# A change to a kernel

A Trainium2 kernel in raw Bass. Each change is traced through the code before it is run; then its result is given, and at the end why.

## The inputs

From the reference program:

~~~python
kernel_name = 'mk_gnn_resnorm_d4_gnn_r32_227a7b'
~~~

The reference program's inputs, by name, type and shape:

~~~text
x: float32 [3125, 64]
src: int32 [103125]
dst: int32 [103125]
edge_attr_64: float32 [103125, 64]
edge_type_4: int32 [103125]
edge_weight: float32 [103125]
L0_gnn_W_Q: float32 [2, 4, 8, 64, 8]
L0_gnn_W_K: float32 [2, 4, 8, 64, 8]
L0_gnn_W_V: float32 [2, 4, 8, 64, 8]
L0_gnn_W_concat: float32 [2, 4, 64, 64]
L0_gnn_sem_w: float32 [2, 64]
L0_gnn_sem_b: float32 [2]
L0_gnn_W_self: float32 [2, 64, 64]
L0_gnn_ln_g: float32 [2, 64]
L0_gnn_ln_b: float32 [2, 64]
L1_gnn_weight: float32 [64, 64]
L1_gnn_bias: float32 [64]
L2_gnn_M_W: float32 [64, 128]
L2_gnn_M_b: float32 [64]
L2_gnn_U_W: float32 [64, 128]
L2_gnn_U_b: float32 [64]
L3_gnn_W1: float32 [64, 64]
L3_gnn_a_src1: float32 [64]
L3_gnn_a_dst1: float32 [64]
L3_gnn_b1: float32 [64]
L3_gnn_W2: float32 [64, 64]
L3_gnn_a_src2: float32 [64]
L3_gnn_a_dst2: float32 [64]
L3_gnn_b2: float32 [64]
~~~

## The kernel

This version passes the check below. Parts that the changes do not touch are left out, as marked.

~~~python
from contextlib import ExitStack
import concourse.bass as bass
from concourse import mybir
P = 128
N = 3125
NB = -(-N // P)
NPAD = NB * P
LAST = N - (NB - 1) * P
E = 103125
C = 64
R = 4
H = 8
D = C // H
EC = 808
HALF = 4
DEPTH = 4
TURN = DEPTH * HALF
ETURN = 2 * HALF
PAIR = 2
PAIRS = (E - NB) // (PAIR * P) + NB
NC = -(-PAIRS * PAIR // TURN) * TURN
TURNS = NC // TURN
CP = NC + TURN
NPK = CP // HALF
ROWS = P * CP
META = 8
ROWW = C + META
(M_REL, M_SRC, M_DLO, M_TYPE, M_WEIGHT, M_SROW, M_SLO, M_SPARE) = range(META)
NOWHERE = 1 << 20
NOBODY = 200.0
SROWW = C + 1
TW = 2 * C
GW = C + 2
UC = C * 0 + 73
BANK = 512
BIG = 1.0e30
assert P * EC >= E and EC % ETURN == 0 and NPAD >= N
F32 = mybir.dt.float32
BF16 = mybir.dt.bfloat16
I32 = mybir.dt.int32
# ... lines 41 to 43 left out
IN_RANGE = "worked out on the chip from 25 blocks, so it is below that"
def psum_column(b):
    return b // 7 * BANK + b % 7 * UC
class Stage:
# ... lines 48 to 52 left out
    def __exit__(self, *a):
        said = self.ctx.__exit__(*a)
        if self.sems and a[0] is None:
            self.nc.clear_and_free_semaphores(self.sems)
            self.nc.all_engine_barrier()
        return said
    def sb(self, name, shape, dt=F32):
        return self.ctx.enter_context(self.nc.sbuf_tensor(f"{self.name}_{name}", shape, dt))
    def ps(self, name, shape, dt=F32):
        return self.ctx.enter_context(self.nc.psum_tensor(f"{self.name}_ps_{name}", shape, dt))
    def sem(self, name):
        self.sems.append(self.nc.alloc_semaphore(f"{self.name}_sem_{name}"))
        return self.sems[-1]
    def block(self):
        return self.ctx.enter_context(self.nc.Block())
def chain(engine, sem):
    count = [0]
    def link(instruction):
        count[0] += 1
        instruction.then_inc(sem, 1)
        engine.wait_ge(sem, count[0])
    return link
def wide(ap, n):
    return ap.unsqueeze(len(ap.shape)).to_broadcast([*ap.shape, n])
def load_constants(nc, g, src):
    with Stage(nc, "load") as s:
        loaded = s.sem("loaded")
        block = s.block()
        @block.sync
        def _(sp):
            n = 0
            for to, of in src:
                sp.dma_start(to, of).then_inc(loaded, 16)
                n += 16
            sp.wait_ge(loaded, n)
        @block.vector
        def _(dve):
            nc.vector.memset(g.ones[:, :], 1.0)
            nc.vector.memset(g.zeros[:, :], 0.0)
            nc.vector.memset(g.fill[:, :, :], 0.0)
def fill_tables(nc, g):
    with Stage(nc, "fill") as s:
        block = s.block()
        @block.vector
        def _(dve):
            nc.vector.memset(g.fill[:, :, C + M_DLO:C + M_DLO + 1], NOBODY)
            nc.vector.memset(g.fill[:, :, C + M_SLO:C + M_SLO + 1], NOBODY)
            nc.vector.memset(g.fill[:, :, C + M_SROW:C + M_SROW + 1].bitcast(I32), NOWHERE)
            nc.vector.memset(g.sfill[:, :, 0:C], 0.0)
            nc.vector.memset(g.sfill[:, :, C:C + 1], NOBODY)
# ... lines 103 to 143 stand in the diff
            sp.dma_start(g.slots.rearrange("(p n u) w -> p n (u w)", p=P, n=n),
                         g.fill[:, :, :].rearrange("p u w -> p (u w)").unsqueeze(1)
                         .to_broadcast([P, n, TURN * ROWW])).then_inc(filled, 16)
            sp.dma_start(g.sslots.rearrange("(p n u) w -> p n (u w)", p=P, n=n),
# ... lines 148 to 241 stand in the diff
    with Stage(nc, "scatter") as s:
        chan = [s.sb(f"chan{h}", [C, HALF * P]) for h in range(2)]
        row = [s.sb(f"row{h}", [P, HALF, ROWW]) for h in range(2)]
        to = [s.sb(f"to{h}", [P, HALF], I32) for h in range(2)]
        ps = [s.ps(f"msg{h}", [P, HALF, C]) for h in range(2)]
        chan_ready = [s.sem(f"chan_ready{h}") for h in range(2)]
        msg_ready = s.sem("msg_ready")
        row_ready = s.sem("row_ready")
        scattered = [s.sem(f"scattered{h}") for h in range(2)]
        row_free = s.sem("row_free")
        opened = s.sem("opened")
        block = s.block()
        @block.sync
        def _(sp):
            sp.sem_inc(row_free, 2)
            with sp.Fori(0, EC // ETURN) as i:
                for h in range(2):
                    sp.wait_ge(msg_ready, 2 * i + h + 1)
                    sp.dma_start(chan[h][:, :], g.attr[:, bass.ds(i * (ETURN * P) + h * HALF * P, HALF * P)]
                                 ).then_inc(chan_ready[h], 16)
        @block.scalar
        def _(act):
            with act.Fori(0, EC // ETURN) as i:
                for h in range(2):
                    act.wait_ge(scattered[h], 16 * HALF * i + 16 * HALF)
                    act.sem_inc(row_free, 1)
        @block.tensor
        def _(pe):
            pe.sem_inc(msg_ready, 2)
            with pe.Fori(0, EC // ETURN) as i:
                for h in range(2):
                    pe.wait_ge(chan_ready[h], 16 * i + 16)
                    pe.wait_ge(row_ready, 2 * i + h + 1)
                    for c in range(HALF):
                        last = nc.tensor.matmul(ps[h][:, c, :], chan[h][:, c * P:(c + 1) * P], g.w_msg_edge[:, :],
                                                start=True, stop=True)
                    last.then_inc(msg_ready, 1)
        @block.vector
        def _(dve):
            dve.sem_inc(row_ready, 2)
            with dve.Fori(0, EC // ETURN) as i:
                for h in range(2):
                    k = 2 * i + h
                    at = i * ETURN + h * HALF
                    dve.wait_ge(msg_ready, k + 3)
                    dve.wait_ge(row_free, k + 1)
                    nc.vector.tensor_tensor(row[h][:, :, 0:C], ps[h][:, :, :],
                                            g.b_msg[:, :].unsqueeze(1).to_broadcast([P, HALF, C]), ALU.add)
                    nc.vector.tensor_copy(row[h][:, :, C:ROWW], g.meta0[:, bass.ds(at, HALF), :])
                    nc.vector.tensor_copy(to[h][:, :], g.row0[:, bass.ds(at, HALF)]).then_inc(row_ready, 1)
        @block.gpsimd
        def _(pool):
            with pool.Fori(0, EC // ETURN) as i:
                for h in range(2):
                    pool.wait_ge(row_ready, 2 * i + h + 3)
                    pool.sem_inc(opened, 1)
                    for c in range(HALF):
                        pool.indirect_dma_start(g.slots, bass.IndirectOffsetOnAxis(ap=to[h][:, c:c + 1], axis=0),
                                                row[h][:, c, :], None, bounds_check=ROWS - 1, oob_is_err=False
                                                ).then_inc(scattered[h], 16)
            for h in range(2):
                pool.wait_ge(scattered[h], 16 * HALF * (EC // ETURN))
def load_meta(nc, g):
    with Stage(nc, "meta") as s:
        loaded = s.sem("loaded")
        block = s.block()
        @block.sync
        def _(sp):
            rows = g.slots.rearrange("(p n) w -> p n w", p=P)
            sp.dma_start(g.meta[:, :, :], rows[:, :, C:ROWW]).then_inc(loaded, 16)
            sp.wait_ge(loaded, 16)
    with Stage(nc, "mask") as s:
        block = s.block()
        @block.vector
        def _(dve):
            for r in range(R):
                nc.vector.tensor_scalar(g.mask[:, :, r], g.meta[:, :, M_TYPE], float(r), None, ALU.is_equal)
def node_product(nc, g, name, src, width, weight, outs):
    GROUP = 5
    units = [(b, o) for b in range(GROUP) for o in outs]
    U = len(units)
    with Stage(nc, name) as s:
        rows = s.sb("rows", [P, GROUP, width])
        cols = s.sb("cols", [width, GROUP, P])
        ps_t = s.ps("t", [width, GROUP, P])
        ps = [s.ps(f"p{j}", [P, BANK]) for j in range(4)]
# ... lines 328 to 333 left out
        block = s.block()
        @block.vector
        def _(dve):
            with dve.Fori(0, NB // GROUP) as i:
                dve.wait_ge(turned, i + 1)
                nc.vector.tensor_copy(rows[:, :, :], src[:, bass.ds(i * GROUP, GROUP), :]).then_inc(rows_ready, 1)
        @block.tensor
        def _(pe):
            pe.sem_inc(turned, 1)
            with pe.Fori(0, NB // GROUP) as i:
                pe.wait_ge(rows_ready, i + 1)
                pe.wait_ge(cols_ready, i + 1)
                pe.sem_inc(opened, 1)
                for b in range(GROUP):
                    last = nc.tensor.transpose(ps_t[:, b, :], rows[:, b, :], g.ident[:, :])
                last.then_inc(turned, 1)
                pe.wait_ge(cols_ready, i + 2)
                for u, (b, (c0, c1, to)) in enumerate(units):
                    before = u - 4 if u >= 4 else max(v for v in range(U) if v % 4 == u % 4) - U if U > u else 0
                    pe.wait_ge(taken, i * U + before + 1 + U)
                    nc.tensor.matmul(ps[u % 4][:, 0:c1 - c0], cols[:, b, :], weight[:, c0:c1],
                                     start=True, stop=True).then_inc(product, 1)
        @block.scalar
        def _(act):
            act.sem_inc(cols_ready, 1)
            act.sem_inc(taken, U)
            with act.Fori(0, NB // GROUP) as i:
                act.wait_ge(turned, i + 2)
                nc.scalar.copy(cols[:, :, :], ps_t[:, :, :]).then_inc(cols_ready, 1)
                for u, (b, (c0, c1, to)) in enumerate(units):
                    act.wait_ge(product, i * U + u + 1)
                    nc.scalar.copy(to[:, bass.ds(i * GROUP + b, 1), :], ps[u % 4][:, 0:c1 - c0].unsqueeze(1)
# ... lines 366 to 371 left out
def two_blocks(nc, engine, packed, k, shift, top):
    word = engine.value_load(packed[0:1, bass.ds(k, 1)])
    return [nc.s_assert_within((word >> (shift * j)) & ((1 << shift) - 1), 0, top,
                               skip_runtime_bounds_check_because=IN_RANGE) for j in range(2)]
def relation_products(nc, g, l):
    with Stage(nc, f"rel{l}") as s:
# ... lines 378 to 383 left out
        block = s.block()
        @block.sync
        def _(sp):
            rows = g.rel_table.rearrange("(r b p) w -> r p b w", r=R, p=P)
            for r in range(R):
                sp.dma_start(rows[r], kv[:, :, r * TW:(r + 1) * TW]).then_inc(written, 16)
            sp.wait_ge(written, 16 * R)
        @block.vector
        def _(dve):
            link = chain(dve, step)
            link(nc.vector.tensor_scalar(q[:, :, :], q[:, :, :], float(D) ** -0.5, None, ALU.mult))
            split_bf16(nc, link, [g.q_split[:, j, :, :] for j in range(3)], q[:, :, :], q[:, :, :])
def relation_pass(nc, g, l):
    W = R * C + R * H
    BY_DVE = 1
    AHEAD = DEPTH - 1
    with Stage(nc, f"relpass{l}") as s:
        idx = [s.sb(f"idx{h}", [P, HALF], I32) for h in range(DEPTH)]
# ... lines 402 to 409 left out
        ps_t = [s.ps(f"t{h}", [P, HALF, 2 * P], BF16) for h in range(2)]
        ps_q = [s.ps(f"q{h}", [P, HALF, R * C]) for h in range(2)]
        ps_s = [s.ps(f"s{j}", [P, BANK]) for j in range(2)]
# ... lines 413 to 428 left out
        block = s.block()
        @block.gpsimd
        def _(pool):
            with pool.Fori(0, TURNS) as i:
                for h in range(DEPTH):
# ... lines 434 to 436 left out
                    pool.sem_inc(opened, 1)
                    for c in range(HALF):
                        pool.indirect_dma_start(row[h][:, c, :], None, g.rel_table,
                                                bass.IndirectOffsetOnAxis(ap=idx[h][:, c:c + 1], axis=0)
                                                ).then_inc(gathered[h], 16)
        @block.scalar
        def _(act):
# ... lines 444 to 446 left out
            act.sem_inc(hot_t_ready, 2)
            act.sem_inc(hot_ready, 2)
            act.sem_inc(value_ready, DEPTH)
            take(0, 0)
            take(1, 1)
            with act.Fori(0, TURNS) as i:
                for h in range(DEPTH):
# ... lines 454 to 458 left out
                    for c in range(HALF):
                        for r in range(0 if c < HALF - BY_DVE else 1, R):
                            last = nc.scalar.mul(val[p][:, c, r * C:(r + 1) * C], row[h][:, c, C:TW],
                                                 g.mask[:, bass.ds(i * TURN + h * HALF + c, 1), r])
                    last.then_inc(value_ready, 1)
# ... lines 464 to 466 left out
        def _(pe):
            def turn(h, k):
                pe.wait_ge(hot_b_ready, k + 3)
                pe.wait_ge(hot_t_ready, k + 1)
                for c in range(HALF):
                    last = nc.tensor.transpose(ps_t[h % 2][:, c, 0:P], hot_b[h][:, c, :], g.ident_b[:, :])
                last.then_inc(turned, 1)
            def query(p, k, b):
                pe.wait_ge(hot_t_ready, k + 3)
                pe.wait_ge(query_used, k + 1)
                for c in range(HALF):
                    for j in range(3):
                        last = nc.tensor.matmul(ps_q[p][:, c, :], hot_t[p][:, c, :],
                                                g.q_split[:, j, bass.ds(b[c // PAIR], 1), :].squeeze(1),
                                                start=(j == 0), stop=(j == 2))
                last.then_inc(query_ready, 1)
            pe.sem_inc(turned, 2)
            pe.sem_inc(query_ready, 2)
            pe.sem_inc(summed, 1)
            for j in range(2):
                last = nc.tensor.matmul(ps_s[j][:, :], g.zeros[:, 0:P], g.zeros[:, :], start=True, stop=True)
            last.then_inc(summed, 1)
            turn(0, 0)
            turn(1, 1)
            query(0, 0, two_blocks(nc, pe, g.blk_dst, 1, 5, NB - 1))
            with pe.Fori(0, TURNS) as i:
                for h in range(DEPTH):
# ... lines 494 to 501 left out
                    for c in range(HALF):
                        last = nc.tensor.matmul(ps_s[c // PAIR][:, 0:W], hot[p][:, c, :], val[p][:, c, :],
                                                start=(c % PAIR == 0), stop=(c % PAIR == PAIR - 1))
                    last.then_inc(summed, 1)
        @block.vector
        def _(dve):
            def hots(h, at, chunks):
                for c in chunks:
                    last = nc.vector.tensor_scalar(hot_b[h][:, c, :], g.iota_b[:, :],
                                                   g.meta[:, bass.ds(at + c, 1), M_DLO], None, ALU.is_equal)
                return last
            def stage(h, at):
                gather_idx(nc, g, idx, h, at, M_REL).then_inc(idx_ready, 1)
            def add(j, b):
                to = g.acc[:, bass.ds(b, 1), :].squeeze(1)
                return nc.vector.tensor_tensor(to, ps_s[j][:, 0:W], to, ALU.add)
            dve.sem_inc(hot_b_ready, 2)
            dve.sem_inc(query_used, 2)
# ... lines 520 to 524 left out
            with dve.Fori(0, TURNS) as i:
                for h in range(DEPTH):
# ... lines 527 to 548 left out
                    nc.vector.tensor_tensor(en_m[:, :, :].rearrange("p c (r h) -> p (c r) h", r=R),
                                            en[:, :, :].rearrange("p c (r h) -> p (c r) h", r=R),
                                            wide(g.mask[:, bass.ds(at, HALF), :].rearrange("p c r -> p (c r)"), H),
                                            ALU.mult).then_inc(masked, 1)
                    hots(ahead, at_ahead, [HALF - 2])
                    dve.wait_ge(masked, k + 1)
                    nc.vector.scalar_tensor_tensor(val[p][:, :, R * C:W], en_m[:, :, :], 0.01, en_m[:, :, :],
                                                   ALU.mult, ALU.max).then_inc(energy_ready, 1)
# ... lines 557 to 569 left out
def layer_norm(nc, g, name, y, affine=None):
    with Stage(nc, name) as s:
# ... lines 572 to 576 left out
        block = s.block()
        @block.scalar
        def _(act):
            act.wait_ge(var_ready, 1)
            nc.scalar.activation(mean[:, :], mean[:, :], ACT.Sqrt).then_inc(sd_ready, 1)
        @block.vector
        def _(dve):
# ... lines 584 to 589 left out
            nc.vector.tensor_scalar(mean[:, :], mean[:, :], 1.0 / C, 1e-5, ALU.mult, ALU.add).then_inc(var_ready, 1)
# ... lines 591 to 597 left out
def relation_nodes(nc, g, l):
    RH = R * H
    with Stage(nc, f"relnode{l}") as s:
# ... lines 601 to 603 left out
        diag = s.sb("diag", [RH, RH])
# ... lines 605 to 609 left out
        with Stage(nc, f"alpha{l}") as a:
# ... lines 611 to 624 left out
            def _(pe):
                pe.wait_ge(part_ready, 1)
                nc.tensor.transpose(ps_a[0:RH, 0:P], part[:, :], g.ident[:, :]).then_inc(turned, 1)
                pe.wait_ge(diag_ready, 1)
                nc.tensor.matmul(ps_b[:, 0:RH], g.ones[0:RH, :], diag[:, :], start=True, stop=True).then_inc(shift_ready, 1)
                pe.wait_ge(sums_ready, 1)
                nc.tensor.matmul(ps_c[:, 0:RH], g.ones[:, :], part[:, :], start=True, stop=True).then_inc(total, 1)
            @block.scalar
            def _(act):
                act.wait_ge(shifted, 1)
                nc.scalar.activation(en[:, :, :], en[:, :, :], ACT.Exp).then_inc(exps, 1)
# ... lines 636 to 670 left out
            def _(act):
                act.wait_ge(shifted, 1)
                nc.scalar.activation(score[:, :, :], score[:, :, :], ACT.Exp).then_inc(exps, 1)
                act.wait_ge(sum_ready, 1)
                nc.scalar.activation(g.own[:, :, :], g.own[:, :, :], ACT.Gelu).then_inc(gelu, 1)
# ... lines 676 to 699 left out
        block = s.block()
        @block.vector
        def _(dve):
            nc.vector.tensor_tensor(g.x[:, :, :], g.x[:, :, :], g.h[:, :, :], ALU.add)
    layer_norm(nc, g, name + "_ln", g.x)
    with Stage(nc, name + "_next") as s:
        block = s.block()
        @block.vector
        def _(dve):
            nc.vector.tensor_copy(g.h[:, :, :], g.x[:, :, :])
# ... lines 710 to 714 left out
def weigh_pass(nc, g):
    with Stage(nc, "weigh") as s:
        split = s.sb("split", [P, 3, NB, C], BF16)
        to = [s.sb(f"to{h}", [P, HALF], I32) for h in range(DEPTH)]
# ... lines 719 to 732 left out
        block = s.block()
        @block.sync
        def _(sp):
            sp.sem_inc(row_free, DEPTH)
            with sp.Fori(0, TURNS) as i:
                for h in range(DEPTH):
                    sp.wait_ge(scattered[h], 16 * HALF * i + 16 * HALF)
                    sp.sem_inc(row_free, 1)
        @block.gpsimd
        def _(pool):
            with pool.Fori(0, TURNS) as i:
                for h in range(DEPTH):
                    pool.wait_ge(row_ready, DEPTH * i + h + 3)
                    pool.sem_inc(opened, 1)
# ... lines 747 to 753 left out
        def _(act):
            act.sem_inc(hot_t_ready, 2)
            with act.Fori(0, TURNS) as i:
                for h in range(DEPTH):
                    k, p = DEPTH * i + h, h % 2
                    act.wait_ge(turned, k + 3)
                    act.wait_ge(found, k + 1)
                    nc.scalar.copy(hot_t[p][:, :, :], ps_t[p][:, :, 0:P]).then_inc(hot_t_ready, 1)
        @block.tensor
        def _(pe):
            def turn(p, k):
                pe.wait_ge(hot_b_ready, k + 1)
                pe.wait_ge(hot_t_ready, k + 1)
                for c in range(HALF):
                    last = nc.tensor.transpose(ps_t[p][:, c, 0:P], hot_b[p][:, c, :], g.ident_b[:, :])
                last.then_inc(turned, 1)
            pe.sem_inc(turned, 2)
            pe.sem_inc(found, 2)
            turn(0, 0)
            with pe.Fori(0, TURNS) as i:
                for h in range(DEPTH):
# ... lines 775 to 779 left out
                    for c in range(HALF):
                        for j in range(3):
                            last = nc.tensor.matmul(ps_x[p][:, c, 0:C], hot_t[p][:, c, :],
                                                    split[:, j, bass.ds(b[c // PAIR], 1), :].squeeze(1),
                                                    start=(j == 0), stop=(j == 2))
                    last.then_inc(found, 1)
        @block.vector
        def _(dve):
            def hots(p, at, k):
                dve.wait_ge(turned, k + 1)
                one_hot(nc, g, hot_b[p][:, :, :], at, M_DLO).then_inc(hot_b_ready, 1)
            dve.sem_inc(row_ready, 2)
            hots(0, 0, 0)
            with dve.Fori(0, TURNS) as i:
                for h in range(DEPTH):
# ... lines 795 to 802 left out
                    gather_idx(nc, g, to, h, at, M_SROW).then_inc(row_ready, 1)
# ... lines 804 to 807 left out
        block = s.block()
        @block.vector
        def _(dve):
            link = chain(dve, step)
            link(nc.vector.tensor_copy(rest[:], of[:]))
            split_bf16(nc, link, [split[:, j] for j in range(3)], rest[:], rest[:])
def open_sums(nc, pe, g, ps_sum):
    for j in range(4):
        last = nc.tensor.matmul(ps_sum[:, j * BANK:(j + 1) * BANK], g.zeros[:, 0:P], g.zeros[:, :],
                                start=True, stop=True, skip_group_check=True)
    return last
def add_sums(nc, pe, ps_sum, col, hot, val, width):
    for c in range(HALF):
        last = nc.tensor.matmul(ps_sum[:, bass.ds(col[c // PAIR], width)], hot[:, c, :], val[:, c, :],
# ... lines 822 to 825 left out
        block = s.block()
        @block.vector
        def _(dve):
            for j in range(-(-NB // 7)):
                n = min(7, NB - 7 * j)
                nc.vector.tensor_copy(out[:, 7 * j:7 * j + n, 0:width],
                                      ps_sum[:, j * BANK:j * BANK + n * UC].rearrange("p (b w) -> p b w", w=UC)
                                      [:, :, 0:width])
def stream_sum_pass(nc, g, name, slots, width, columns, node, weight, out):
    with Stage(nc, name) as s:
        LOAD = 2 * HALF
        RING = 4
# ... lines 838 to 840 left out
        rows_ready = [s.sem(f"rows_ready{h}") for h in range(RING)]
        hot_ready = s.sem("hot_ready")
        summed = s.sem("summed")
        src = slots.rearrange("(p n) w -> p n w", p=P)
# ... lines 845 to 847 left out
        with Stage(nc, name + "_block") as t:
            block = t.block()
            @block.sync
            def _(sp):
                with sp.Fori(0, loops) as i:
                    for h in range(RING):
                        sp.wait_ge(summed, 2 * RING * i + 2 * h + 2)
                        sp.dma_start(rows[h][:, :, :], src[:, bass.ds((RING * i + h) * LOAD, LOAD), :]
                                     ).then_inc(rows_ready[h], 16)
            @block.vector
            def _(dve):
                with dve.Fori(0, loops) as i:
                    for n, (h, q) in enumerate(steps):
# ... lines 861 to 863 left out
                        dve.wait_ge(summed, k + 2 * RING - 3)
                        for c in range(HALF):
                            where = node(rows[h], q * HALF + c, at + c)
                            if weight is None:
                                last = nc.vector.tensor_scalar(hot[n % 4][:, c, :], g.iota[:, :], where, None,
                                                               ALU.is_equal)
                            else:
                                last = nc.vector.tensor_scalar(hot[n % 4][:, c, :], g.iota[:, :], where,
                                                               weight(at + c), ALU.is_equal, ALU.mult)
                        last.then_inc(hot_ready, 1)
            @block.tensor
            def _(pe):
                packed = g.col_src if weight is None else g.col_dst
                pe.sem_inc(summed, 2 * RING - 1)
# ... lines 878 to 887 left out
def message_pass(nc, g, out):
    with Stage(nc, "message") as s:
# ... lines 890 to 892 left out
        both = [s.sb(f"both{h}", [P, HALF, C]) for h in range(2)]
# ... lines 894 to 904 left out
        with Stage(nc, "message_block") as t:
            block = t.block()
            @block.sync
            def _(sp):
                src = g.slots.rearrange("(p n) w -> p n w", p=P)
                with sp.Fori(0, TURNS) as i:
                    for h in range(DEPTH):
                        sp.wait_ge(both_ready, DEPTH * i + h + 1)
                        sp.dma_start(own[h][:, :, :], src[:, bass.ds(i * TURN + h * HALF, HALF), 0:C]
                                     ).then_inc(own_ready[h], 16)
            @block.gpsimd
            def _(pool):
                with pool.Fori(0, TURNS) as i:
                    for h in range(DEPTH):
                        pool.wait_ge(idx_ready, DEPTH * i + h + 1)
                        pool.sem_inc(opened, 1)
# ... lines 921 to 925 left out
            def _(dve):
                dve.sem_inc(both_ready, DEPTH)
                for h in range(DEPTH):
                    gather_idx(nc, g, idx, h, h * HALF, M_SRC).then_inc(idx_ready, 1)
                with dve.Fori(0, TURNS) as i:
                    for h in range(DEPTH):
# ... lines 932 to 934 left out
                        one_hot(nc, g, hot[h % 2][:, :, :], at, M_DLO).then_inc(hot_ready, 1)
# ... lines 936 to 940 left out
                        gather_idx(nc, g, idx, h, at + TURN, M_SRC).then_inc(idx_ready, 1)
            @block.scalar
            def _(act):
                act.sem_inc(val_ready, 2)
                with act.Fori(0, TURNS) as i:
                    for h in range(DEPTH):
                        k = DEPTH * i + h
                        act.wait_ge(both_ready, k + 1 + DEPTH)
                        act.wait_ge(summed, k + 1)
                        nc.scalar.activation(val[h % 2][:, :, :], both[h % 2][:, :, :], ACT.Relu).then_inc(val_ready, 1)
            @block.tensor
            def _(pe):
                pe.sem_inc(summed, 1)
# ... lines 954 to 962 left out
def gat_max_pass(nc, g, l):
    with Stage(nc, f"gatmax{l}") as s:
# ... lines 965 to 967 left out
        far = [s.sb(f"far{h}", [P, HALF, P]) for h in range(2)]
# ... lines 969 to 972 left out
        ps = [s.ps(f"t{h}", [P, HALF, P]) for h in range(2)]
# ... lines 974 to 987 left out
        block = s.block()
        to = g.gat_rows.rearrange("(p n) w -> p n w", p=P)
        @block.sync
        def _(sp):
            with sp.Fori(0, TURNS) as i:
                for h in range(DEPTH):
                    sp.wait_ge(gathered[h], 16 * HALF * i + 16 * HALF)
                    sp.dma_start(to[:, bass.ds(i * TURN + h * HALF, HALF), :], row[h][:, :, :]).then_inc(stored[h], 16)
            for h in range(DEPTH):
                sp.wait_ge(stored[h], 16 * TURNS)
        @block.scalar
        def _(act):
            def measure(h, p, k):
                act.wait_ge(idx_ready, k + 1)
                act.wait_ge(score_ready, k + 1)
                for c in range(HALF):
                    last = nc.scalar.activation(far[p][:, c, :], g.iota[:, :], ACT.Abs, bias=dlo[h][:, c:c + 1],
                                                scale=-1.0)
# ... lines 1006 to 1026 left out
        def _(pe):
            def turn(p):
                for c in range(HALF):
                    last = nc.tensor.transpose(ps[p][:, c, :], score[p][:, c, :], g.ident[:, :])
# ... lines 1031 to 1040 left out
        def _(dve):
# ... lines 1042 to 1046 left out
            def lift(j, b):
                to = g.top[:, bass.ds(b, 1)]
# ... lines 1049 to 1056 left out
            with dve.Fori(0, TURNS) as i:
                before = two_blocks(nc, dve, g.blk_dst, DEPTH * i, 5, NB - 1)
                b = two_blocks(nc, dve, g.blk_dst, DEPTH * i + 1, 5, NB - 1)
                for h in range(DEPTH):
# ... lines 1061 to 1067 left out
                    for c in range(HALF):
                        last = nc.vector.tensor_scalar(score[p][:, c, :], g.iota[:, :], dlo[h][:, c:c + 1],
# ... lines 1070 to 1085 left out
                    before, b = b, after
# ... lines 1087 to 1093 left out
def look_up(nc, g, b, dlo, nodes, to, junk):
    for c in range(HALF):
        last = nc.vector.scalar_tensor_tensor(junk[:, c, :], g.iota[:, :], dlo[:, c:c + 1],
# ... lines 1097 to 1099 left out
def spread_nodes(nc, g, name, of, to):
    with Stage(nc, name) as s:
        by_block = s.sb("by_block", [NB, P])
        ps = s.ps("turn", [NB, P])
# ... lines 1104 to 1106 left out
        block = s.block()
        @block.tensor
        def _(pe):
            nc.tensor.transpose(ps[:, :], of, g.ident[:, :]).then_inc(turned, 1)
        @block.vector
        def _(dve):
            dve.wait_ge(turned, 1)
            nc.vector.tensor_copy(by_block[:, :], ps[:, :]).then_inc(taken, 1)
        @block.sync
        def _(sp):
            sp.wait_ge(taken, 1)
            sp.dma_start(g.node_row, by_block[:, :]).then_inc(moved, 16)
            sp.wait_ge(moved, 16)
            sp.dma_start(to[:, :, :], g.node_row.unsqueeze(0).to_broadcast([P, NB, P])).then_inc(moved, 16)
            sp.wait_ge(moved, 32)
def gat_sum_pass(nc, g, l, out):
    with Stage(nc, f"gatleaky{l}") as s:
        step = s.sem("step")
        block = s.block()
        @block.vector
        def _(dve):
            nc.vector.scalar_tensor_tensor(g.edge_leaky[:, 0:NC], g.edge_score[:, 0:NC], 0.2, g.edge_score[:, 0:NC],
                                           ALU.mult, ALU.max)
            nc.vector.memset(g.edge_leaky[:, NC:CP], 0.0)
    with Stage(nc, f"gatsum{l}") as s:
        RING = 8
# ... lines 1133 to 1135 left out
        ONES = 2
# ... lines 1137 to 1139 left out
        far = [s.sb(f"far{h}", [P, ONES, P]) for h in range(2)]
# ... lines 1141 to 1156 left out
        src = g.gat_rows.rearrange("(p n) w -> p n w", p=P)
        with Stage(nc, f"gatsum{l}_block") as t:
            block = t.block()
            @block.sync
            def _(sp):
                with sp.Fori(0, loops) as i:
                    for h in range(LOADS):
                        sp.wait_ge(summed, RING * i + 2 * h + 2)
                        sp.dma_start(rows[h][:, :, :], src[:, bass.ds((LOADS * i + h) * LOAD, LOAD), :]
                                     ).then_inc(rows_ready[h], 16)
# ... lines 1167 to 1210 left out
            def _(act):
# ... lines 1212 to 1216 left out
                with act.Fori(0, loops) as i:
                    for n in range(RING):
# ... lines 1219 to 1221 left out
                        for c in range(ONES):
                            last = nc.scalar.activation(far[n % 2][:, c, :], g.iota[:, :], ACT.Abs,
# ... lines 1224 to 1259 left out
        block = s.block()
        @block.scalar
        def _(act):
            act.wait_ge(square, 1)
            nc.scalar.activation(norm[:, :], norm[:, :], ACT.Sqrt).then_inc(root, 1)
# ... lines 1265 to 1278 left out
        block = s.block()
        @block.sync
        def _(sp):
            sp.dma_start(table.rearrange("(b p) w -> p b w", p=P), rows[:, :, :]).then_inc(stored, 16)
            sp.wait_ge(stored, 16)
# ... lines 1284 to 1292 left out
            def _(dve):
                nc.vector.tensor_copy(pair[:, :, 0:C], g.h[:, :, :])
        node_product(nc, g, "msgu", pair, 2 * C, g.w_upd, [(0, C, g.h)])
        step = s.sem("step")
        block = s.block()
        @block.vector
        def _(dve):
            link = chain(dve, step)
            link(nc.vector.tensor_tensor(g.h[:, :, :], g.h[:, :, :], g.b_upd.unsqueeze(1).to_broadcast([P, NB, C]),
                                         ALU.add))
            link(nc.vector.tensor_scalar(g.h[:, :, :], g.h[:, :, :], 0.0, None, ALU.max))
# ... lines 1304 to 1307 left out
        both = s.sb("both", [P, 2, NB])
# ... lines 1309 to 1334 left out
            def _(dve):
                link = chain(dve, step)
                def leaky(to, a, b):
                    link(nc.vector.tensor_tensor(tmp[:, :, 0], a, b, ALU.add))
                    link(nc.vector.scalar_tensor_tensor(to, tmp[:, :, 0], 0.2, tmp[:, :, 0], ALU.mult, ALU.max))
                leaky(both[:, 1, :], g.top[:, :], both[:, 0, :])
                leaky(self_e[:, :], table[:, :, C + 1], both[:, 0, :])
# ... lines 1342 to 1346 left out
            def _(dve):
                nc.vector.tensor_tensor(self_e[:, :], self_e[:, :], both[:, 1, :], ALU.subtract).then_inc(exp_in, 1)
            @block.scalar
            def _(act):
                act.wait_ge(exp_in, 1)
                nc.scalar.activation(self_e[:, :], self_e[:, :], ACT.Exp)
        gat_sum_pass(nc, g, l, agg)
        step = s.sem("step")
        block = s.block()
# ... lines 1356 to 1372 left out
def build(nc, d, out, stop=None):
    g = Held()
    ctx = ExitStack()
    with ctx:
        def sb(name, shape, dt=F32):
            return ctx.enter_context(nc.sbuf_tensor(name, shape, dt))
# ... lines 1379 to 1382 left out
        g.blk_dst = sb("blk_dst", [1, 1 + NPK], I32)
        g.col_dst = sb("col_dst", [1, 1 + NPK], I32)
        g.blk_src = sb("blk_src", [1, 1 + NPK], I32)
        g.col_src = sb("col_src", [1, 1 + NPK], I32)
        g.ident = sb("ident", [P, P])
        g.iota = sb("iota", [P, P])
        g.before = sb("before", [P, P])
# ... lines 1390 to 1392 left out
        g.zeros = sb("zeros", [P, BANK])
        g.ones = sb("ones", [P, P])
        g.pair_slot = sb("pair_slot", [NB, CP // PAIR])
# ... lines 1396 to 1451 left out
        with ExitStack() as relations:
# ... lines 1453 to 1456 left out
            for l in range(2):
                with nc.sbuf_tensor(f"acc{l}", [P, NB, R * C + R * H], F32) as acc:
# ... lines 1459 to 1484 left out
        block = s.block()
        @block.sync
        def _(sp):
            full = (NB - 1) * P
            sp.dma_start(out[0:full, :].rearrange("(b p) c -> p b c", p=P), what[:, 0:NB - 1, :]).then_inc(stored, 16)
            sp.dma_start(out[full:N, :], what[0:LAST, NB - 1, :]).then_inc(stored, 16)
            sp.wait_ge(stored, 32)
# ... lines 1492 to 1547 left out
~~~

## The check

Each version is built for the chip and then run in the instruction-level simulator with its race detector on. The run must end, and the outputs must be finite and agree with the reference within bounds. A version can fail by a data race, a semaphore race, a deadlock, NaN or inf, wrong values, a read of memory that it has not written, or a refusal by the build. The simulator fills memory that was never written with NaN and refuses most reads of bytes that still belong to an earlier tile.

## Change 1, to the kernel above

~~~diff
--- before.py
+++ after.py
@@ -103,41 +103,55 @@
             nc.vector.tensor_copy(g.ident_b[:, :], g.ident[:, :])
             nc.vector.tensor_copy(g.iota_b[:, :], g.iota[:, :])
 def route(nc, g):
+    RING = 5
+    PLACE = (0, 1, 0, 1, 2)
+    KEYS = range(2)
     with Stage(nc, "route") as s:
+        two = lambda name, shape, dt=F32: [s.sb(f"{name}{k}", shape, dt) for k in KEYS]
         hi_i = s.sb("hi_i", [P, EC], I32)
-        hi = s.sb("hi", [P, EC])
         lo_i = s.sb("lo_i", [P, EC], I32)
-        eq = s.sb("eq", [P, EC])
-        cum = s.sb("cum", [P, EC])
-        hit = s.sb("hit", [P, EC])
-        rank = s.sb("rank", [P, EC])
+        hi = two("hi", [P, EC])
         ones = s.sb("ones", [P, EC])
-        cnt = s.sb("cnt", [P, 32])
-        base = s.sb("base", [P, 32])
-        padded = s.sb("padded", [NB, 1])
-        padded_i = s.sb("padded_i", [NB, 1], I32)
-        start = s.sb("start", [NB, 1])
-        diag = s.sb("diag", [NB, NB])
-        begun = s.sb("begun", [NB, CP // PAIR])
+        far = [s.sb(f"far{r}", [P, EC]) for r in range(3)]
+        eq = [s.sb(f"eq{r}", [P, EC]) for r in range(RING)]
+        cum = [s.sb(f"cum{r}", [P, EC]) for r in range(RING)]
+        hit = [s.sb(f"hit{r}", [P, EC]) for r in range(RING)]
+        cnt = two("cnt", [P, 32])
+        base = two("base", [P, 32])
+        padded_i = two("padded_i", [NB, 1], I32)
+        padded = two("padded", [NB, 1])
+        start = two("start", [NB, 1])
+        diag = two("diag", [NB, NB])
+        begun = two("begun", [NB, CP // PAIR])
         blk = s.sb("blk", [1, CP // PAIR])
         bank_no = s.sb("bank_no", [1, CP // PAIR])
         col = s.sb("col", [1, CP // PAIR])
-        ps_tot = s.ps("tot", [NB, 1])
-        ps_start = s.ps("start", [NB, 1])
+        ps_tot = s.ps("tot", [NB, 2])
         ps_base = s.ps("base", [P, NB])
+        ps_start = s.ps("start", [NB, 2])
         ps_blk = s.ps("blk", [1, CP // PAIR])
+        ps_rank = [s.ps(f"rank{k}", [P, 2 * BANK]) for k in KEYS]
         filled = s.sem("filled")
         step = s.sem("step")
-        loop = [s.sem(f"loop{j}") for j in range(4)]
+        keyed = s.sem("keyed")
+        tallied = s.sem("tallied")
         counted = s.sem("counted")
         totals = s.sem("totals")
         rounded = s.sem("rounded")
         started = s.sem("started")
         diagonal = s.sem("diagonal")
         based = s.sem("based")
+        based_taken = s.sem("based_taken")
         begun_ready = s.sem("begun_ready")
         blocks = s.sem("blocks")
-        block = s.block()
+        blocks_taken = s.sem("blocks_taken")
+        measured = s.sem("measured")
+        eq_ready = s.sem("eq_ready")
+        scanned = s.sem("scanned")
+        hit_ready = s.sem("hit_ready")
+        ranked = s.sem("ranked")
+        block = s.block()
+        pieces = [(0, BANK), (BANK, EC)]
         @block.sync
         def _(sp):
             n = CP // TURN
@@ -148,94 +162,146 @@
                          g.sfill[:, :, :].rearrange("p u w -> p (u w)").unsqueeze(1)
                          .to_broadcast([P, n, TURN * SROWW])).then_inc(filled, 16)
             sp.wait_ge(filled, 32)
+        @block.scalar
+        def _(act):
+            act.sem_inc(measured, 2)
+            act.sem_inc(eq_ready, 2)
+            for k in KEYS:
+                act.wait_ge(keyed, k + 1)
+                with act.Fori(0, NB // RING) as i:
+                    for r in range(RING):
+                        b, j = i * RING + r, i * RING + (k * NB + r)
+                        act.wait_ge(eq_ready, j + 1)
+                        nc.scalar.activation(far[PLACE[r]][:, :], hi[k][:, :], ACT.Abs, bias=g.iota[:, bass.ds(b, 1)],
+                                             scale=-1.0).then_inc(measured, 1)
+                        act.wait_ge(measured, j + 3)
+                        act.wait_ge(hit_ready, j + 1)
+                        nc.scalar.activation(eq[r][:, :], far[PLACE[r]][:, :], ACT.Relu, bias=g.ones[:, 0:1],
+                                             scale=-1.0).then_inc(eq_ready, 1)
         @block.tensor
         def _(pe):
-            for k in range(2):
+            pe.sem_inc(ranked, RING)
+            for k in KEYS:
+                for c0, c1 in pieces:
+                    nc.tensor.matmul(ps_rank[k][:, c0:c1], g.zeros[:, 0:P], g.zeros[:, 0:c1 - c0],
+                                     start=True, stop=True, skip_group_check=True)
+            for k in KEYS:
                 pe.wait_ge(counted, k + 1)
-                nc.tensor.matmul(ps_tot[:, :], cnt[:, 0:NB], g.ones[:, 0:1],
+                nc.tensor.matmul(ps_tot[:, k:k + 1], cnt[k][:, 0:NB], g.ones[:, 0:1],
                                  start=True, stop=True).then_inc(totals, 1)
+            for k in KEYS:
                 pe.wait_ge(rounded, k + 1)
-                nc.tensor.matmul(ps_start[:, :], g.before[0:NB, 0:NB], padded[:, :],
+                nc.tensor.matmul(ps_start[:, k:k + 1], g.before[0:NB, 0:NB], padded[k][:, :],
                                  start=True, stop=True).then_inc(started, 1)
+            for k in KEYS:
                 pe.wait_ge(diagonal, k + 1)
-                nc.tensor.matmul(ps_base[:, :], g.before[:, :], cnt[:, 0:NB], start=True, stop=False)
-                nc.tensor.matmul(ps_base[:, :], g.ones[0:NB, :], diag[:, :],
+                if k > 0:
+                    pe.wait_ge(based_taken, k)
+                nc.tensor.matmul(ps_base[:, :], g.before[:, :], cnt[k][:, 0:NB], start=True, stop=False)
+                nc.tensor.matmul(ps_base[:, :], g.ones[0:NB, :], diag[k][:, :],
                                  start=False, stop=True).then_inc(based, 1)
+            for k in KEYS:
+                if k > 0:
+                    pe.wait_ge(blocks_taken, k)
                 pe.wait_ge(begun_ready, k + 1)
-                nc.tensor.matmul(ps_blk[:, :], g.ones[0:NB, 0:1], begun[:, :],
+                nc.tensor.matmul(ps_blk[:, :], g.ones[0:NB, 0:1], begun[k][:, :],
                                  start=True, stop=True).then_inc(blocks, 1)
+                with pe.Fori(0, NB // RING) as i:
+                    for r in range(RING):
+                        pe.wait_ge(hit_ready, i * RING + (k * NB + r + 1 + RING))
+                        for c0, c1 in pieces:
+                            last = nc.tensor.matmul(ps_rank[k][:, c0:c1], g.ident[:, :], hit[r][:, c0:c1],
+                                                    start=False, stop=True, skip_group_check=True)
+                        last.then_inc(ranked, 1)
         @block.vector
         def _(dve):
             link = chain(dve, step)
+            dve.sem_inc(tallied, RING)
+            dve.sem_inc(hit_ready, RING)
+            plan = [(g.dst_i, g.blk_dst, g.col_dst, M_DLO, None), (g.src_i, g.blk_src, g.col_src, M_SLO, M_SROW)]
             link(nc.vector.memset(ones[:, :], 1.0))
-            plan = [(g.dst_i, g.blk_dst, g.col_dst, M_DLO, None), (g.src_i, g.blk_src, g.col_src, M_SLO, M_SROW)]
             for k, (key, blk_out, col_out, m_lo, m_row) in enumerate(plan):
                 link(nc.vector.tensor_scalar(hi_i[:, :], key[:, :], 7, None, ALU.logical_shift_right))
-                link(nc.vector.tensor_copy(hi[:, :], hi_i[:, :]))
-                link(nc.vector.scalar_tensor_tensor(hi[:, :], g.absent[:, :], 100.0, hi[:, :], ALU.mult, ALU.add))
+                link(nc.vector.tensor_copy(hi[k][:, :], hi_i[:, :]))
+                link(nc.vector.scalar_tensor_tensor(hi[k][:, :], g.absent[:, :], 100.0, hi[k][:, :], ALU.mult, ALU.add))
+                dve.sem_inc(keyed, 1)
                 link(nc.vector.tensor_scalar(lo_i[:, :], key[:, :], P - 1, None, ALU.bitwise_and))
                 link(nc.vector.tensor_copy(g.meta0[:, :, m_lo], lo_i[:, :]))
-                link(nc.vector.memset(rank[:, :], 0.0))
-                with dve.Fori(0, NB) as b:
-                    at = b + k * NB
-                    nc.vector.tensor_scalar(eq[:, :], hi[:, :], g.iota[:, bass.ds(b, 1)], None,
-                                            ALU.is_equal).then_inc(loop[0], 1)
-                    dve.wait_ge(loop[0], at + 1)
-                    nc.vector.tensor_tensor_scan(cum[:, :], ones[:, :], eq[:, :], 0.0,
-                                                 ALU.mult, ALU.add).then_inc(loop[1], 1)
-                    dve.wait_ge(loop[1], at + 1)
-                    nc.vector.scalar_tensor_tensor(hit[:, :], cum[:, :], -1.0, eq[:, :],
-                                                   ALU.add, ALU.mult).then_inc(loop[2], 1)
-                    nc.vector.tensor_copy(cnt[:, bass.ds(b, 1)], cum[:, EC - 1:EC])
-                    dve.wait_ge(loop[2], b + 2 * k * NB + 1)
-                    nc.vector.tensor_tensor(rank[:, :], rank[:, :], hit[:, :], ALU.add).then_inc(loop[3], 1)
-                    dve.wait_ge(loop[3], b + 2 * k * NB + 1)
-                dve.engine_nop().then_inc(counted, 1)
+            for k in KEYS:
+                with dve.Fori(0, NB // RING) as i:
+                    for r in range(RING):
+                        b, j = i * RING + r, i * RING + (k * NB + r)
+                        dve.wait_ge(tallied, j + 1)
+                        nc.vector.scalar_tensor_tensor(cum[r][:, :], hi[k][:, :], g.iota[:, bass.ds(b, 1)], ones[:, :],
+                                                       ALU.is_equal, ALU.mult, accum_out=cnt[k][:, bass.ds(b, 1)]
+                                                       ).then_inc(tallied, 1)
+                dve.wait_ge(tallied, (k + 1) * NB + RING)
+                dve.sem_inc(counted, 1)
+            for k in KEYS:
                 dve.wait_ge(totals, k + 1)
-                link(nc.vector.tensor_scalar(padded_i[:, :], ps_tot[:, :], float(PAIR * P - 1), None, ALU.add))
-                link(nc.vector.tensor_scalar(padded_i[:, :], padded_i[:, :], 8, 8,
+                link(nc.vector.tensor_scalar(padded_i[k][:, :], ps_tot[:, k:k + 1], float(PAIR * P - 1), None, ALU.add))
+                link(nc.vector.tensor_scalar(padded_i[k][:, :], padded_i[k][:, :], 8, 8,
                                              ALU.logical_shift_right, ALU.logical_shift_left))
-                nc.vector.tensor_copy(padded[:, :], padded_i[:, :]).then_inc(rounded, 1)
+                nc.vector.tensor_copy(padded[k][:, :], padded_i[k][:, :]).then_inc(rounded, 1)
+            for k in KEYS:
                 dve.wait_ge(started, k + 1)
-                link(nc.vector.tensor_copy(start[:, :], ps_start[:, :]))
-                nc.vector.tensor_scalar(diag[:, :], g.ident[0:NB, 0:NB], start[:, 0:1], None,
+                link(nc.vector.tensor_copy(start[k][:, :], ps_start[:, k:k + 1]))
+                nc.vector.tensor_scalar(diag[k][:, :], g.ident[0:NB, 0:NB], start[k][:, 0:1], None,
                                         ALU.mult).then_inc(diagonal, 1)
-                nc.vector.tensor_scalar(begun[:, :], g.pair_slot[:, :], start[:, 0:1], None,
+                nc.vector.tensor_scalar(begun[k][:, :], g.pair_slot[:, :], start[k][:, 0:1], None,
                                         ALU.is_ge).then_inc(begun_ready, 1)
+            for k in KEYS:
                 dve.wait_ge(based, k + 1)
-                link(nc.vector.tensor_copy(base[:, 0:NB], ps_base[:, :]))
-                with dve.Fori(0, NB) as b:
-                    nc.vector.tensor_scalar(hit[:, :], hi[:, :], g.iota[:, bass.ds(b, 1)], base[:, bass.ds(b, 1)],
-                                            ALU.is_equal, ALU.mult).then_inc(loop[2], 1)
-                    dve.wait_ge(loop[2], b + (2 * k + 1) * NB + 1)
-                    nc.vector.tensor_tensor(rank[:, :], rank[:, :], hit[:, :], ALU.add).then_inc(loop[3], 1)
-                    dve.wait_ge(loop[3], b + (2 * k + 1) * NB + 1)
-                link(nc.vector.tensor_copy(hi_i[:, :], rank[:, :]))
-                link(nc.vector.tensor_scalar(lo_i[:, :], hi_i[:, :], P - 1, None, ALU.bitwise_and))
-                link(nc.vector.tensor_scalar(hi_i[:, :], hi_i[:, :], 7, None, ALU.logical_shift_right))
-                link(nc.vector.tensor_copy(eq[:, :], lo_i[:, :]))
-                link(nc.vector.tensor_copy(cum[:, :], hi_i[:, :]))
-                link(nc.vector.scalar_tensor_tensor(hit[:, :], eq[:, :], float(CP), cum[:, :], ALU.mult, ALU.add))
-                to = g.row0[:, :] if m_row is None else g.meta0[:, :, m_row].bitcast(I32)
-                link(nc.vector.scalar_tensor_tensor(to, g.absent[:, :], float(NOWHERE), hit[:, :], ALU.mult, ALU.add))
+                nc.vector.tensor_scalar(base[k][:, 0:NB], ps_base[:, :], -1.0, None, ALU.add).then_inc(based_taken, 1)
+            dve.wait_ge(based_taken, 2)
+            for k, (key, blk_out, col_out, m_lo, m_row) in enumerate(plan):
+                with dve.Fori(0, NB // RING) as i:
+                    def scan(r):
+                        j = i * RING + (k * NB + r)
+                        dve.wait_ge(eq_ready, j + 3)
+                        dve.wait_ge(hit_ready, j + 1)
+                        nc.vector.tensor_tensor_scan(cum[r][:, :], ones[:, :], eq[r][:, :], 0.0,
+                                                     ALU.mult, ALU.add).then_inc(scanned, 1)
+                    def place(r):
+                        b, j = i * RING + r, i * RING + (k * NB + r)
+                        dve.wait_ge(scanned, j + 1)
+                        dve.wait_ge(ranked, j + 1)
+                        nc.vector.scalar_tensor_tensor(hit[r][:, :], cum[r][:, :], base[k][:, bass.ds(b, 1)],
+                                                       eq[r][:, :], ALU.add, ALU.mult).then_inc(hit_ready, 1)
+                    scan(0)
+                    for r in range(1, RING):
+                        scan(r)
+                        place(r - 1)
+                    place(RING - 1)
                 dve.wait_ge(blocks, k + 1)
-                link(nc.vector.tensor_scalar(blk[:, :], ps_blk[:, :], -1.0, None, ALU.add))
+                nc.vector.tensor_scalar(blk[:, :], ps_blk[:, :], -1.0, None, ALU.add).then_inc(blocks_taken, 1)
+                dve.wait_ge(blocks_taken, k + 1)
                 link(nc.vector.tensor_scalar(bank_no[:, :], blk[:, :], 7.0, None, ALU.is_ge))
                 for edge in (14.0, 21.0):
                     link(nc.vector.scalar_tensor_tensor(bank_no[:, :], blk[:, :], edge, bank_no[:, :], ALU.is_ge, ALU.add))
                 link(nc.vector.tensor_scalar(bank_no[:, :], bank_no[:, :], float(BANK - 7 * UC), None, ALU.mult))
                 link(nc.vector.scalar_tensor_tensor(col[:, :], blk[:, :], float(UC), bank_no[:, :], ALU.mult, ALU.add))
                 for of, to, shift in ((blk, blk_out, 5), (col, col_out, 12)):
-                    two = of[:, :].rearrange("a (h j) -> a h j", j=PAIR)
+                    both = of[:, :].rearrange("a (h j) -> a h j", j=PAIR)
                     link(nc.vector.memset(to[:, 0:1], 0))
-                    link(nc.vector.scalar_tensor_tensor(to[:, 1:1 + NPK], two[:, :, 1], float(1 << shift), two[:, :, 0],
-                                                        ALU.mult, ALU.add))
-            link(nc.vector.tensor_copy(eq[:, :], g.typ_i[:, :]))
-            link(nc.vector.tensor_copy(g.meta0[:, :, M_TYPE], eq[:, :]))
-            link(nc.vector.tensor_copy(cum[:, :], g.src_i[:, :]))
-            link(nc.vector.scalar_tensor_tensor(g.meta0[:, :, M_REL].bitcast(I32), eq[:, :], float(NPAD), cum[:, :],
+                    link(nc.vector.scalar_tensor_tensor(to[:, 1:1 + NPK], both[:, :, 1], float(1 << shift),
+                                                        both[:, :, 0], ALU.mult, ALU.add))
+                dve.wait_ge(ranked, (k + 1) * NB + RING)
+                link(nc.vector.tensor_copy(hi_i[:, :], ps_rank[k][:, 0:EC]))
+                link(nc.vector.tensor_scalar(lo_i[:, :], hi_i[:, :], P - 1, None, ALU.bitwise_and))
+                link(nc.vector.tensor_scalar(hi_i[:, :], hi_i[:, :], 7, None, ALU.logical_shift_right))
+                chunk = hi[k]
+                link(nc.vector.tensor_copy(chunk[:, :], hi_i[:, :]))
+                link(nc.vector.scalar_tensor_tensor(chunk[:, :], lo_i[:, :], float(CP), chunk[:, :], ALU.mult, ALU.add))
+                to = g.row0[:, :] if m_row is None else g.meta0[:, :, m_row].bitcast(I32)
+                link(nc.vector.scalar_tensor_tensor(to, g.absent[:, :], float(NOWHERE), chunk[:, :], ALU.mult, ALU.add))
+            typ, src = cum[0], cum[1]
+            link(nc.vector.tensor_copy(typ[:, :], g.typ_i[:, :]))
+            link(nc.vector.tensor_copy(g.meta0[:, :, M_TYPE], typ[:, :]))
+            link(nc.vector.tensor_copy(src[:, :], g.src_i[:, :]))
+            link(nc.vector.scalar_tensor_tensor(g.meta0[:, :, M_REL].bitcast(I32), typ[:, :], float(NPAD), src[:, :],
                                                 ALU.mult, ALU.add))
-            link(nc.vector.tensor_copy(g.meta0[:, :, M_SRC].bitcast(I32), cum[:, :]))
+            link(nc.vector.tensor_copy(g.meta0[:, :, M_SRC].bitcast(I32), src[:, :]))
             link(nc.vector.tensor_copy(g.meta0[:, :, M_WEIGHT], g.weight0[:, :]))
             link(nc.vector.memset(g.meta0[:, :, M_SPARE:M_SPARE + 1], 0.0))
 def scatter_edges(nc, g):
~~~

### Trace

1. Hunk by hunk.
- Hunk 1, declarations in `route`: RING=5, PLACE=(0,1,0,1,2). `hi`, `cnt`, `base`, `padded`, `start`, `diag`, `begun` become one per key. New rings are `far`×3, `eq`/`cum`/`hit`×5, each [128,808] fp32. `ps_tot` and `ps_start` become [25,2], `ps_rank[k]` is [128,1024]. New semaphores: `keyed`, `tallied`, `based_taken`, `blocks_taken`, `measured`, `eq_ready`, `scanned`, `hit_ready`, `ranked`. `loop[0..3]` and `rank` go.
- Hunk 2, scalar: a new block, Abs into `far`, Relu into `eq`.
- Hunk 2, tensor: zero matmuls open `ps_rank`, the small matmuls are regrouped by stage, identity matmuls add `hit[r]`.
- Hunk 2, vector: counting through `accum_out`, `base` minus 1, a scan/place pipeline, rank read from PSUM, `typ, src = cum[0], cum[1]`.

2. PSUM space. `ps_tot`, `ps_base`, `ps_start` are small. For `ps_blk`: PAIRS = (103125-25)//256+25 = 427, NC = 864, CP = 880, CP//2 = 440 fp32, 1760 bytes, under one bank. With a bank each that is 4, plus 2×2 for `ps_rank`: 8 of 8. `pieces` are 512 and 296 columns, one bank each if `ps_rank` starts on a bank. The allocator's alignment is not printed. SBUF: 23 arrays of 3232 bytes against 8 before, about 48 KiB more. The persistent allocations are left out, so the total cannot be formed.

3. Banks shared by both keys. `ps_tot` is 8 bytes per partition on partitions 0-24, so columns 0 and 1 lie in one bank and quadrant 0. The Trainium skill, "PSUM — Partial Sum Buffer", states that two engines on one bank and quadrant at once collide even at disjoint columns, so the guard has to be by bank, not address. Is the PE write of `ps_tot[:, 1:2]` ordered against the DVE read of `ps_tot[:, 0:1]`?
- PE, k=1: `pe.wait_ge(counted, 2)`, then the matmul.
- DVE raises `counted` to 2 after `dve.wait_ge(tallied, 55)`, then `dve.wait_ge(totals, 1)`.
- `totals` is already 1: the k=0 matmul was released at `counted`=1, a whole 25-block loop earlier.
- So DVE issues `tensor_scalar(padded_i[0], ps_tot[:, 0:1], ...)` straight after the increment that releases PE's second matmul. DVE's `totals`≥2 wait comes only after that read, and PE waits on nothing the read increments.
The write and the read are unordered, and they start at nearly the same moment. The old code ran key 0 to its end before `counted` reached 2; that order went with the regrouping.

4. `ps_start`, the same question. PE k=0 waits `rounded`≥1, PE k=1 waits `rounded`≥2. DVE attaches the second `rounded` increment to `tensor_copy(padded[1], ...)`, then passes `started`≥1 and runs `tensor_copy(start[0], ps_start[:, 0:1])`. PE's matmul into `ps_start[:, 1:2]` is released by that same increment, with no wait on the read. A second unordered pair in one bank and quadrant.

5. `ps_base` and `ps_blk`. The k=1 write of `ps_base` follows `pe.wait_ge(based_taken, 1)`, incremented by the DVE read itself. `ps_blk` for k=1 follows `pe.wait_ge(blocks_taken, 1)`, likewise. Reads wait `based` and `blocks`. Both are ordered.

6. Counting loop. `tallied` starts at 5. Trip j waits `tallied`≥j+1: j=0..4 pass at once, j=5 needs 6, the completion of j=0, last writer of `cum[0]`; j=49 needs 50, completion of j=44. After key 0 the wait is 30 = 5+25, after key 1 it is 55. `cnt[k][:, 0:25]` is written before PE reads it, provided the increment covers the accumulator write. The Trainium skill, "VectorE: DVE Perf Modes", says such an op is two instructions; which of them carries `then_inc` is builder behaviour that is not printed. Values: (hi==b)×1 summed over 808 gives the count, if the reduction is a sum.

7. Scalar loop. `measured` and `eq_ready` start at 2. `keyed` is raised after a `link` wait, so `hi[k]` is complete.
- Relu j waits `measured`≥j+3, its own Abs: j=0 needs 3, j=49 needs 52.
- Abs j waits `eq_ready`≥j+1, Relu j-2 complete. The previous user of the `far` slot: r=0 uses slot 0, last used at r=2 of the trip before, j-3; r=1 slot 1, j-3; r=2 and r=3, j-2; r=4, j-5. All are at most j-2.
- Relu j waits `hit_ready`≥j+1. With the start of 5 this is place j-5 complete, the last reader of `eq[r]`. For j=0..4 it needs only DVE's opening increment.
- Value: relu(1-|b-hi|) is 1 at hi=b and 0 at other integers, given `g.iota` column b holds b, as the old `is_equal` used it.

8. Scan and place. Scan j waits `eq_ready`≥j+3 (Relu j) and `hit_ready`≥j+1 (place j-5 has read `cum[r]`). Place j waits `scanned`≥j+1 and `ranked`≥j+1; `ranked` starts at 5, so j=5 needs PE's trip 0. PE trip j waits `hit_ready`≥j+6, place j. Every wait points to a smaller j or an earlier stage of the same j, and Relu j+1, which DVE's scan j+1 ahead of place j waits for, needs only place j-4, so no cycle forms. At the key boundary PE waits `blocks_taken`≥1, which DVE gives after its loop and before `dve.wait_ge(ranked, 30)`, which needs only PE's key 0 loop. `base[k]` is covered by `dve.wait_ge(based_taken, 2)`.

9. `ps_rank`. The zero matmuls have `start=True` and write all of columns 0:808, so the bits are set and later `start=False` matmuls add. The same PSUM page states matmuls complete in program order, so `last.then_inc(ranked, 1)` covers both pieces. DVE reads `ps_rank[0]` at `ranked`≥30 while PE writes `ps_rank[1]`, a different pair of banks under step 2's assumption. Value: (cum + base - 1)×eq equals the old (cum-1)×eq + base×eq. Ranks stay under 128×880 = 112640, exact in fp32; how an fp32 identity matmul rounds, the Trainium skill does not say.

10. `chunk = hi[k]` is overwritten after `ranked`≥(k+1)×25+5. That chains back through place, scan, Relu and Abs of the key's last block, so ACT has finished reading it. `cum[0]`, `cum[1]` are reused after `ranked`≥55. The int32 `lo_i` as a stream input holds 0..127 and converts exactly.

11. Weighing. The semaphore counts close in steps 5 to 10. Open but unprinted: SBUF room, PSUM alignment at exactly 8 banks, and the `accum_out` increment. What the printed lines show is step 3: PE's write of `ps_tot[:, 1:2]` and DVE's read of `ps_tot[:, 0:1]` share a bank and quadrant with no order on any schedule, and step 4 repeats it on `ps_start`. `ps_tot` is met first. The forecast is a PSUM bank conflict reported as a data race; a pass would need the detector to track bytes only.

Verdict before the run: it fails with a data race (chance of passing: 17 in 100).

### Result

The version failed with a data race.

~~~text
PsumBankConflict: PSUM bank conflict (core 0): DVE READ(route_ps_tot) and the earlier PE WRITE(route_ps_tot) both use PSUM bank 0, partitions 0-31, and nothing orders them: the earlier instruction is PE instruction #6 and engine DVE is only synchronized with PE instructions through #5.
Prior Instruction I-293 :  PE Matmult wait:S[route_sem_counted]>=2 out=[dt.float32@route_ps_tot_set+1:[[2, 25], [1, 1]]] in=[dt.float32@ones_set:[[128, 128], [1, 1]], dt.float32@route_cnt1_set:[[32, 128], [1, 25]]] start_tensor_calc=True stop_tensor_calc=True tile_size=(128, 32) tile_position=(0, 0)  update:S[route_sem_totals]++1
Current Instruction I-537 : DVE TensorScalarPtr wait:S[route_sem_totals]>=1 out=[dt.int32@route_padded_i0_set:[[1, 25], [1, 1]]] in=[dt.float32@route_ps_tot_set:[[2, 25], [1, 1]], 255] op0=AluOpType.add reverse0=False op1=AluOpType.bypass reverse1=False apply_transpose=False is_tensor_scalar_addr=False is_scalar_tensor_tensor=False is_tensor_tensor_scan=False negate_second_output=False  update:S[route_sem_step]++1
~~~

## Trying a fix

Steps 3 and 4 found this: I-293, PE's `ps_tot[:, 1:2]` write, is unordered with I-537, DVE's read behind `totals`>=1, in bank 0. A repair must complete both column writes before either read; waiting for 2 on `totals` and `started` does, keeping the regrouping.

~~~diff
--- before.py
+++ after.py
@@ -239,5 +239,5 @@
                 dve.sem_inc(counted, 1)
             for k in KEYS:
-                dve.wait_ge(totals, k + 1)
+                dve.wait_ge(totals, 2)
                 link(nc.vector.tensor_scalar(padded_i[k][:, :], ps_tot[:, k:k + 1], float(PAIR * P - 1), None, ALU.add))
                 link(nc.vector.tensor_scalar(padded_i[k][:, :], padded_i[k][:, :], 8, 8,
@@ -245,5 +245,5 @@
                 nc.vector.tensor_copy(padded[k][:, :], padded_i[k][:, :]).then_inc(rounded, 1)
             for k in KEYS:
-                dve.wait_ge(started, k + 1)
+                dve.wait_ge(started, 2)
                 link(nc.vector.tensor_copy(start[k][:, :], ps_start[:, k:k + 1]))
                 nc.vector.tensor_scalar(diag[k][:, :], g.ident[0:NB, 0:NB], start[k][:, 0:1], None,
~~~

Both PE writes to each bank now complete before DVE's first read, and none follows. No cycle forms: the second write needs only `counted` or `rounded` at 2, which DVE raises before the new wait. The second start=True matmul keeps column 0's data. Remaining risks are the sum in `accum_out`, the fp32 rank accumulation and later ring waits, none reached yet; those waits count out by hand, so a pass is likelier. Chance of passing: 85 in 100.

The patched version passed the check.

The pass confirms that both waits together leave no reported conflict; neither was run alone, so the `ps_start` one is unproven, and the patched version was not run on a chip. It cures the fault, giving up key 0's read overlapping key 1's matmul. The forecast's "none reached yet" is false for `accum_out`: `counted`≥2, for which I-293 waited, follows both counting loops; only the sums' values were still unchecked. The try's "must" is too strict as well: holding key 1's matmul until key 0's read has completed, as `based_taken` does for `ps_base`, would also order the pair.

## Why change 1 failed

The rule is in the Trainium skill, "PSUM — Partial Sum Buffer": two engines on one bank and quadrant must be ordered even at disjoint columns. In the original kernel DVE finished its key 0 reads before it let PE begin key 1's small matmuls, which ordered each pair. A chip is exposed too: by that page an overlap raises `PSUM_COLLISION` and colliding reads mostly return wrong data (not run).

The trace in hindsight. Steps 3 and 4 decided it. Step 2 rested on unprinted allocator alignment and left-out SBUF allocations, step 6 on the builder's placing of the `accum_out` increment, step 7 on the left-out contents of `g.iota`. The patched version keeps those lines, so the build accepts the space, and the simulator accepts the counts and the fp32 identity matmul of step 9. One clause of step 9 is false: PE does not write `ps_rank[1]` while DVE reads `ps_rank[0]`. That read is inside `link`, so DVE waits for it before the key 1 places, on which PE's key 1 rank matmuls wait through `hit_ready`. The message settles step 11's doubt: the detector tracks the bank and a range of partitions, not only bytes.

To carry over. When a change packs several matmul outputs into columns of one PSUM tensor and regroups the loops by stage, check each VectorE or ScalarE access of one column, read or write, against every access by another engine to the other columns of that bank and quadrant. A wait for the column's own producer does not order a read against a neighbour's write that comes after that producer.
